# A change to a kernel

A Trainium2 kernel in raw Bass. Each change is traced through the code before it is run; then its result is given, and at the end why.

## The inputs

From the reference program:

~~~python
kernel_name = 'mk_flamingo_gated_d4_seqx_r8_aca9c9'
~~~

The reference program's inputs, by name, type and shape:

~~~text
x: float32 [16, 128, 128]
ctx_768: float32 [16, 77, 96]
g_xattn: float32 [4]
g_ffn: float32 [4]
L0_xattn_wq: float32 [128, 128]
L0_xattn_bq: float32 [128]
L0_xattn_wk: float32 [96, 128]
L0_xattn_bk: float32 [128]
L0_xattn_wv: float32 [96, 128]
L0_xattn_bv: float32 [128]
L0_xattn_wo: float32 [128, 128]
L0_xattn_bo: float32 [128]
L0_ffn_uzman_embeddings: float32 [8, 128]
L0_ffn_W1: float32 [8, 128, 512]
L0_ffn_b1: float32 [8, 512]
L0_ffn_W2: float32 [8, 512, 128]
L0_ffn_b2: float32 [8, 128]
L0_ffn_onbellek_durumu: float32 [8]
L1_xattn_Wq: float32 [128, 1024]
L1_xattn_Wk: float32 [96, 1024]
L1_xattn_Wv: float32 [96, 1024]
L1_xattn_Wo: float32 [1024, 128]
L1_xattn_bo: float32 [128]
L1_ffn_gate_w: float32 [128, 8]
L1_ffn_gate_b: float32 [8]
L1_ffn_expert_w: float32 [8, 128, 128]
L1_ffn_expert_b: float32 [8, 128]
L2_xattn_Wq: float32 [128, 128]
L2_xattn_bq: float32 [128]
L2_xattn_Wk: float32 [96, 128]
L2_xattn_bk: float32 [128]
L2_xattn_Wv: float32 [96, 128]
L2_xattn_bv: float32 [128]
L2_ffn_rms_w: float32 [128]
L2_ffn_gate_w: float32 [8, 128]
L2_ffn_W1: float32 [8, 128, 512]
L2_ffn_b1: float32 [8, 512]
L2_ffn_W2: float32 [8, 512, 128]
L2_ffn_b2: float32 [8, 128]
L3_xattn_Wq: float32 [128, 128]
L3_xattn_bq: float32 [128]
L3_xattn_Wk: float32 [96, 128]
L3_xattn_bk: float32 [128]
L3_xattn_Wv: float32 [96, 128]
L3_xattn_bv: float32 [128]
L3_xattn_Wo: float32 [128, 128]
L3_xattn_bo: float32 [128]
L3_ffn_W_fc: float32 [512, 128]
L3_ffn_ln_w: float32 [512]
L3_ffn_ln_b: float32 [512]
L3_ffn_W_proj: float32 [128, 512]
~~~

## The kernel

This version passes the check below. Parts that the changes do not touch are left out, as marked.

~~~python
from contextlib import ExitStack
import concourse.bass as bass
import numpy as np
from concourse import mybir
F32 = mybir.dt.float32
F32R = mybir.dt.float32r
U32 = mybir.dt.uint32
I32 = mybir.dt.int32
ALU = mybir.AluOpType
ACT = mybir.ActivationFunctionType
AX = mybir.AxisListType
P = 128
B = 16
# ... lines 14 to 18 left out
NG = B // GB
# ... lines 20 to 22 left out
HG = 4
# ... lines 24 to 37 left out
C_MASK = 128
C_PAD = C_MASK + HG
C_UP = C_PAD + P
# ... lines 41 to 50 left out
NCONST = C_IOTA + 32
def constants():
    c = np.zeros((P, NCONST), np.float32)
    c[:, C_ID:C_ID + P] = np.eye(P)
    for j in range(HG):
        c[:, C_MASK + j] = (np.arange(P) % 32) // D8 == j
        c[:, C_PAD + 32 * j + D8 * j:C_PAD + 32 * j + D8 * j + D8] = 1
# ... lines 58 to 70 left out
def build(nc, a, out):
    ctx = ExitStack()
    with ctx:
# ... lines 74 to 77 left out
        ps = ctx.enter_context(nc.psum_tensor("banks", [P, 8, 512], F32))
# ... lines 79 to 90 left out
        const = place("const", [P, NCONST])
        x = place("x", [P, B, D])
# ... lines 93 to 98 left out
        chi = place("chi", [P, B, SP], F32R)
        clo = place("clo", [P, B, SP], F32R)
# ... lines 101 to 107 left out
        idn = const[:, C_ID:C_ID + P]
# ... lines 109 to 145 left out
        pT = [place(f"pT{i}", [P, 4, 512], F32, lregion) for i in range(2)]
# ... lines 147 to 151 left out
        ctok = nc.alloc_sbuf_tensor_at("ctok", [SK, B, DC], F32, offset=wregion[0])
# ... lines 153 to 206 left out
        rr8 = place("rr8", [P, P], F32, s)
        oT8 = place("oT8", [P, P], F32, s)
        s = [sa, s[1]]
        oT = place("oT", [P, C1, P], F32, s)
# ... lines 211 to 219 left out
        ld = sems("loaded", "const", "x", "xrest", "ctx", "gate", "a", "r", "l1raw", "b", "l3")
        su = sems("setup", "zero", "rows", "hi", "lo", "tanh", "pe", "scratch", "plink", "vlink", "blank")
        fr = sems("front", "var", "rstd", "shift", "xn", "xt", "hi", "lo")
        h8 = sems("heads8", "w", "pads", "kst", "qst", "kmm", "khi", "klo", "kin", "kbd", "qmm", "qhi", "qlo", "qin", "vmm", "v",
                  "s", "max", "nt", "nq", "st", "exp", "o", "oT", "y", "x", "b")
# ... lines 225 to 228 left out
        h64 = sems("heads64", "qmm", "kmm", "vmm", "q", "k", "v", "s", "sub", "exp", "rden",
                   "prob", "t", "pT", "o", "oT", "y", "x")
# ... lines 231 to 241 left out
        def done(kind):
            return {"h8": (h8.x, B), "ff": (mo.x, 2), "h64": (h64.x, B), "mx": (mx.x, NG),
# ... lines 244 to 275 left out
        class Link:
            def __init__(self, eng, s_):
                self.eng, self.sem, self.n = eng, s_, 0
            def mark(self, ins):
                self.n += 1
                ins.then_inc(self.sem, 1)
            def wait(self, back=0):
                assert self.n > back
                self.eng.wait_ge(self.sem, self.n - back)
            def link(self, ins):
                self.mark(ins)
                self.wait()
        @block.sync
        def _(sp):
# ... lines 290 to 323 left out
            def experts(run):
# ... lines 325 to 340 left out
                if run == 0:
                    sp.wait_ge(h8.st, 4 * (B - GB))
# ... lines 343 to 385 left out
            sp.dma_start(const[:, :], a["const"]).then_inc(ld.const, 16)
# ... lines 387 to 393 left out
            sp.dma_start(x[:, GB:B, :], xd[:, GB:B, :]).then_inc(ld.xrest, 16)
# ... lines 395 to 456 left out
        def _(pool):
            def rsqrt_front(n):
# ... lines 459 to 463 left out
                pool.tensor_tensor(rstd[:, :], vv[:, :], const[:, C_HALF:C_HALF + GB], ALU.pow).then_inc(fr.rstd, 1)
# ... lines 465 to 471 left out
            def keys(run, b):
                g, T = b // GB, b + B * run
# ... lines 474 to 478 left out
                m = const[0:96, C_MASK:C_MASK + HG].unsqueeze(1).unsqueeze(3).to_broadcast([96, HG, HG, SP])
                pool.tensor_tensor(kbd[b % NB8][0:96, :, :, :].bitcast(F32R), kb, m, ALU.mult).then_inc(h8.kbd, 1)
            def token_roots(hh):
                pool.wait_ge(mo.var, hh + 1)
                pool.tensor_tensor(rstd8[:, :], vv8[:, :], const[:, C_HALF:C_HALF + HT], ALU.pow).then_inc(mo.rstd, 1)
            def length_roots(hh):
                pool.wait_ge(mo.nn, hh + 1)
                pool.tensor_tensor(rs[:, 1, :], rs[:, 0, :], const[:, C_PLUS:C_PLUS + HT], ALU.pow).then_inc(mo.rn, 1)
# ... lines 487 to 490 left out
            def heads8(run, phase):
                rows = a_raw[:, 4 * P:5 * P]
                for b in range(B):
                    if b + 2 < B:
# ... lines 495 to 503 left out
                    if run == 0 and b == 4:
                        pool.wait_ge(mo.w_ss, 1)
                        pool.tensor_tensor(emb_s[:, 1:2], emb_s[:, 0:1], const[0:E, C_PLUS:C_PLUS + 1], ALU.pow)\
# ... lines 507 to 538 left out
            pool.wait_ge(ld.const, 16)
# ... lines 540 to 620 left out
            for i in range(2):
                pool.memset(pT[i][:, :, :], 0.0)
            scratch8()
            collect(2)
            rsqrt_front(6 * NG)
            rsqrt_front(6 * NG + 1)
            keys(1, 0)
            keys(1, 1)
            collect(3)
            heads8(1, 6)
            for g in range(NG):
                if g < NG - 2:
                    rsqrt_front(g + 7 * NG + 2)
                pool.wait_ge(fr.xn, upto(g + 7 * NG))
                if g == 0:
                    pool.wait_ge(tn.w, 5)
                xt = x[:, GB * g:GB * g + GB, :]
                pool.tensor_tensor(xt, xt, cb[:, :].unsqueeze(1).to_broadcast([P, GB, D]), ALU.add).then_inc(tn.cb, 1)
                pool.wait_ge(tn.var, g + 1)
                pool.tensor_tensor(tv[:, 3, :], tv[:, 2, :], const[:, C_HALF:C_HALF + GB], ALU.pow).then_inc(tn.rstd, 1)
        @block.scalar
        def _(act):
            def copy(o_, i_, **kw):
                return act.activation(o_, i_, ACT.Copy, **kw)
            def scaled(gn, n):
                act.wait_ge(fr.shift, shifts(n))
                for t in range(GB):
                    ins = act.activation(xn[:, t, :], x[:, gn * GB + t, :], ACT.Identity, bias=mb[:, t:t + 1],
                                         scale=rstd[:, t:t + 1])
                ins.then_inc(fr.xn, 1)
            def front(n):
                if n in DROPPED:
                    return
                act.wait_ge(fr.xt, upto(n))
                if n in PLAIN:
                    copy(xT[n % 2], ps[:, 7, :]).then_inc(fr.lo, 1)
                else:
                    copy(xhi[:, :], ps[:, 7, :]).then_inc(fr.hi, 1)
            def attend(hs, G, scale, outputs, own_values):
                def exps(i, units):
                    for u in units:
                        act.wait_ge(hs.sub, 4 * (4 * G + i) + u + 1)
                        e_ = sh[i % 2][:, u, :, :].rearrange("p h t -> p (h t)")
                        act.activation(e_, e_, ACT.Exp, scale=scale).then_inc(hs.exp, 1)
                for i in range(GB + 2):
                    if i >= 2:
                        outputs(G, i - 2)
                    if i < GB:
                        exps(i, (0, 1))
                    if i == 0:
                        own_values(G, 0)
                        if G == 0:
                            front(2 * NG + 1)
                    if 1 <= i <= GB:
                        for u in range(4):
                            act.wait_ge(hs.t, 4 * (4 * G + i - 1) + u + 1)
                            copy(prob[0:SK, u, :], ps[0:SK, 2 + u, :]).then_inc(hs.pT, 1)
                    if i < GB:
                        exps(i, (2, 3))
                    if i == 0:
                        own_values(G, 1)
            def key_hi(run, g):
                act.wait_ge(h8.kmm, g + NG * run + 1)
                if g + NG * run >= 2:
                    act.wait_ge(h8.kst, 16 * (g + NG * run - 1))
                copy(kc[:, g % 2, 0, :], ps[:, 2 + g % 2, 0:GB * SP]).then_inc(h8.khi, 1)
            def pick_rows(run, first=0, last=NB8):
                act.wait_ge(h8.pads, 16 * (run + 1))
                for i in range(first, last):
                    ins = copy(kbd[i][96:P, :, :, :].rearrange("p u j t -> p (u j t)").bitcast(F32R),
                               k[1][96:P, :, :, :].rearrange("p u b t -> p (u b t)"))
                if last == NB8:
                    ins.then_inc(su.rows, 1)
            def heads8(run, phase):
                bq = a_raw[:, 5 * P:5 * P + 1]
                def query_hi(g):
                    G = g + NG * run
                    act.wait_ge(h8.qmm, G + 1)
                    if G:
                        act.wait_ge(h8.qin, 16 * 3 * G)
                    act.activation(qc[:, 0, :], ps[:, 7, :], ACT.Identity, bias=bq).then_inc(h8.qhi, 1)
                def own_values(g, bank):
                    G = g + NG * run
                    act.wait_ge(h8.vmm, G + 1)
# ... lines 705 to 711 stand in the diff
                        ins = copy(blocks, ps[0:SK, bank, b * P:b * P + P].rearrange("p (u j d) -> p u j d", u=4, j=HG))
                    ins.then_inc(h8.v, 1)
                def exps(b, units):
                    T = b + B * run
                    for u in units:
                        act.wait_ge(h8.st, 4 * T + u + 1)
# ... lines 718 to 724 stand in the diff
                    act.wait_ge(h8.nt, b + B * run + 1)
                    copy(q[b // GB % 2][96:P, :, b % GB, :].bitcast(F32R), ps[96:P, 6, 0:P].unsqueeze(1).to_broadcast([32, HG, P]))\
                        .then_inc(h8.nq, 1)
                if run == 0:
                    key_hi(0, 0)
                    pick_rows(0, 0, 1)
                query_hi(0)
                if run == 0:
                    for g in range(1, NG):
                        context(g)
                    pick_rows(0, 1)
                own_values(0, 0)
                for g in range(2 if run else 1, NG):
                    key_hi(run, g)
                    if run == 0 and g == 1:
                        scaled(1, 1)
                if run == 0:
                    act.wait_ge(ld.gate, 32)
                    act.activation(tg[:, :, :], tg[:, :, :], ACT.Tanh).then_inc(su.tanh, 1)
                front(NG * phase + 1)
                shift(0)
                for b in range(B):
                    g = b // GB
                    exps(b, (0, 1))
                    if b % GB == 3 and g < NG - 1 and NG * phase + g + 2 in ON_ACT:
                        scaled((g + 2) % NG, NG * phase + g + 2)
                    if b % GB == 0 and g < NG - 1:
                        query_hi(g + 1)
                    exps(b, (2, 3))
                    if b + 1 < B:
                        shift(b + 1)
                    if b % GB == 2 and g < NG - 1:
                        own_values(g + 1, 7)
                    if b % GB == 3 and g < NG - 1:
                        front(NG * phase + g + 2)
                    if run == 0 and b in (11, 12):
                        turned(0, b - 11)
                    if run == 0 and b == 15:
                        tanh(0)
            def turned(hh, a_):
                if hh and a_ == 0:
                    act.wait_ge(mo.r, hh)
                act.wait_ge(mo.turn, 2 * hh + a_ + 1)
                if hh >= 2:
                    copy(xT8[:, a_, :], ps[:, routed(hh)[a_], :], scale=rmsw[:, 0:1]).then_inc(mo.xT, 1)
                else:
                    copy(xT8[:, a_, :], ps[:, routed(hh)[a_], :]).then_inc(mo.xT, 1)
            def tanh(hh):
                act.wait_ge(mo.d, hh + 1)
                t_ = (rt[:, 3, :, :], rt[:, 2, :, :]) if hh >= 2 else (rs[:, 9, :], rs[:, 8, :])
                act.activation(t_[0], t_[1], ACT.Tanh, scale=0.5).then_inc(mo.tanh, 1)
            def experts(run, func):
                def hidden(T):
                    act.wait_ge(mo.h, T + 1)
                    act.wait_ge(wup_in[T % NW], 16 * (T // NW + 1))
                    if T >= 3:
                        act.wait_ge(mo.o, T - 2)
                    for c in range(NC_HID):
                        ins = act.activation(hT[T % 3][:, c, :], ps[:, T % 2, c * P:c * P + P], func,
                                             bias=wup[T % NW][:, HID + c:HID + c + 1])
                    ins.then_inc(mo.act, 1)
                if run:
                    tanh(2)
                turned(2 * run + 1, 0)
                turned(2 * run + 1, 1)
                tanh(2 * run + 1)
                for h in range(2):
                    hh = 2 * run + h
                    for i in range(TILES[run]):
                        hidden(BASE[hh] + i)
                        if hh == 1 and i in (5, 6, 12, 13):
                            j = (5, 6, 12, 13).index(i)
                            act.wait_ge(h64.qmm, j // 2 + 1)
                            copy(folded(0, j), ps[0:DC, 2 + j % 2, :].rearrange("p (c d) -> p c d", c=4)).then_inc(su.hi, 1)
                        if hh == 3 and 4 <= i < 6:
                            key_hi(1, i - 4)
                        if hh == 3 and i == 8:
                            pick_rows(1)
                        if hh == 3 and i == 14:
                            scaled(0, 6 * NG)
# ... lines 805 to 807 left out
            def heads64():
# ... lines 809 to 821 left out
                def outputs(g, b):
                    for half in range(2):
                        act.wait_ge(h64.o, 2 * (4 * g + b) + half + 1)
                        copy(oT[:, 4 * half:4 * half + 4, :].rearrange("p c t -> p (c t)"), ps[:, 6 + half, :])\
                            .then_inc(h64.oT, 1)
# ... lines 827 to 916 left out
        def _(pe):
# ... lines 918 to 931 left out
            def attend(hs, G, scores, own_values, values, project, prepare=None):
                for i in range(GB + 2):
# ... lines 934 to 945 left out
                    if 1 <= i <= GB:
                        for u in range(4):
                            if u == 2 and i >= 2:
                                project(G, i - 2)
                            if u % 2 == 0:
                                pe.wait_ge(hs.prob, 2 * (4 * G + i - 1) + u // 2 + 1)
                            if i >= 2:
                                pe.wait_ge(hs.pT, n - 8 + u + 1)
                            for h_ in range(4):
                                ins = pe.transpose(ps[0:SK, 2 + u, h_ * P:h_ * P + P], sh[(i - 1) % 2][:, u, h_, :], idn)
                            ins.then_inc(hs.t, 1)
                    if i < GB:
                        for u in (2, 3):
                            pe.wait_ge(hs.sub, n + u - 1)
                            scores(G, i, u).then_inc(hs.s, 1)
                    if i == 0:
                        own_values(G, 1)
                    if 1 <= i <= GB:
                        if i >= 2:
                            pe.wait_ge(hs.x, 4 * G + i - 1)
                        values(G, i - 1)
            def keys8(run, g):
                G = NG * run + g
                if g == 0:
                    pe.wait_ge(h8.w, run + 1)
                    if run:
                        pe.wait_ge(mo.xb, 8)
                if g >= 2:
                    pe.wait_ge(h8.klo, G - 1)
                if run == 0:
                    pe.wait_ge(su.lo, g + 1)
                split3(ps[:, 2 + g % 2, 0:GB * SP], tuple(w_[0:K1, 1, :] for w_ in w8),
                       tuple(c_[0:K1, GB * g:GB * g + GB, :].rearrange("p b t -> p (b t)") for c_ in (chi, clo)))\
                    .then_inc(h8.kmm, 1)
            def heads8(run, phase):
                G0, T0 = NG * run, B * run
                def queries(g):
                    pe.wait_ge(fr.lo, upto(g + NG * phase))
                    split3(ps[:, 7, :], tuple(w_[:, 0, :] for w_ in w8), xs).then_inc(h8.qmm, 1)
                def own_values(g, bank):
                    if g:
                        pe.wait_ge(h8.qlo, G0 + g + 1)
                    for b in range(GB):
                        ins = split3(ps[0:SK, bank, b * P:b * P + P],
                                     tuple(c_[0:K1, GB * g + b, 0:SK] for c_ in (chi, clo)),
                                     tuple(w_[0:K1, 2, :] for w_ in w8))
                    ins.then_inc(h8.vmm, 1)
                def next_front(g):
                    if g:
                        pe.wait_ge(h8.v, G0 + g)
                    else:
                        pe.wait_ge(h8.qlo, G0 + 1)
                    front(NG * phase + g + 1)
                def scores(b, pair):
                    T, q_ = T0 + b, q[b // GB % 2]
                    if pair == 0 and b % GB == 0:
                        pe.wait_ge(h8.qin, 16 * 3 * (G0 + b // GB + 1))
                    if pair == 0:
                        pe.wait_ge(h8.kbd, T + 1)
                    if T or pair:
                        pe.wait_ge(h8.max, 2 * T + pair)
                    for i in range(2):
                        ins = pe.matmul(ps[:, i, 0:HG * SP], q_[0:96, 2 * pair + i, b % GB, :].bitcast(F32R),
                                        kbd[b % NB8][0:96, 2 * pair + i, :, :].rearrange("p j t -> p (j t)").bitcast(F32R),
                                        start=True, stop=True)
                    ins.then_inc(h8.s, 1)
                def turn_max(b):
                    T = T0 + b
                    pe.wait_ge(h8.max, 2 * T + 2)
                    if T:
                        pe.wait_ge(h8.nq, T)
                    pe.transpose(ps[:, 6, 0:P], nm8[:, :], idn).then_inc(h8.nt, 1)
                def shifted(b, units):
                    T, q_ = T0 + b, q[b // GB % 2]
                    for u in units:
                        if u == 0:
                            pe.wait_ge(h8.nq, T + 1)
                        if 4 * T + u >= 2:
                            pe.wait_ge(h8.exp, 4 * T + u - 1)
                        for j in range(HG):
                            ins = pe.matmul(ps[0:SK, 2 + u % 2, j * P:j * P + P], kbd[b % NB8][:, u, j, 0:SK].bitcast(F32R),
                                            q_[:, u, b % GB, :].bitcast(F32R), start=True, stop=True)
                        ins.then_inc(h8.st, 1)
# ... lines 1029 to 1042 stand in the diff
                        for j in range(HG):
                            at = (b % GB) * 512 + u * P + 32 * j
                            ins = pe.matmul(ps[32 * j:32 * j + 32, 4 + b % 2, 0:P], vp[b // GB % 2][:, at:at + 32],
                                            pT[b % 2][:, u, j * P:j * P + P], start=(u == 0), stop=(u == 3))
                    ins.then_inc(h8.o, 1)
                def project(b):
                    pe.wait_ge(h8.oT, T0 + b + 1)
                    o_ = ps[:, 4 + b % 2, 2 * P:3 * P]
                    pe.matmul(o_, oT8[:, :], a_raw[:, 3 * P:4 * P], start=True, stop=True).then_inc(h8.y, 1)
                if run == 0:
                    keys8(0, 0)
                queries(0)
                if run == 0:
                    for g in range(1, NG):
                        context(g)
                own_values(0, 0)
                for g in range(2 if run else 1, NG):
                    keys8(run, g)
                next_front(0)
                pe.wait_ge(su.rows, run + 1)
                pe.wait_ge(su.scratch, 3 if run else 1)
                pe.wait_ge(h8.klo, G0 + NG)
                pe.wait_ge(h8.v, G0 + 1)
                scores(0, 0)
                scores(0, 1)
                turn_max(0)
                for b in range(B + 2):
                    g = b // GB
                    if b + 1 < B:
                        scores(b + 1, 0)
                    if b < B:
                        shifted(b, (0, 1))
                    if 1 <= b <= B:
                        sums(b - 1)
                    if b % GB == 0 and g < NG - 1:
                        queries(g + 1)
                    if b >= 2:
                        project(b - 2)
                    if b + 1 < B:
                        scores(b + 1, 1)
                    if b < B:
                        shifted(b, (2, 3))
                    if 1 <= b <= B:
                        values(b - 1)
                    if b + 1 < B:
                        turn_max(b + 1)
                    if b % GB == 2 and g < NG - 1:
                        if run and g == 2:
                            pe.wait_ge(tn.w, 1)
                        if run == 0 and g == 1:
                            pe.wait_ge(mo.w, 1)
                        own_values(g + 1, 7)
                    if b % GB == 3 and g < NG - 1:
                        next_front(g + 1)
                    if run == 0 and b == 5:
                        gate_rows(0)
                    if run == 0 and b in (11, 12):
                        turn(0, b - 11)
                    if run == 0 and b == 13:
                        logits(0)
                    if run == 0 and b == B:
                        ranks(0)
                    if run and b == 9:
                        ternary_scale()
                    if run and b == 13:
                        ternary_means()
                    if run and b == B:
                        pe.wait_ge(tn.w, 2)
                        pe.wait_ge(h8.max, 2 * (T0 + B))
                        hidden3(0)
                        pe.wait_ge(tn.w, 5)
                        front(NG * phase + NG + 1)
            def gate_rows(run):
                n_ = E if run else 2 * E
                if run:
                    pe.wait_ge(ld.r, 16 * 9)
                else:
                    pe.wait_ge(mo.w_ss, 2)
                    pe.wait_ge(h8.qlo, 3)
                for j in range(n_ // E):
                    ins = pe.transpose(ps[:, 6 if run else 7, 8 * j:8 * j + E], emb[2 * run][:, 2 * j, :],
                                       const[0:E, C_ID:C_ID + E])
# ... lines 1125 to 1144 left out
            def ranks(hh):
# ... lines 1146 to 1148 left out
                pe.matmul(o_, const[:, C_TRI:C_TRI + P], asg[:, 0, 4:5 + HT, :].rearrange("p t e -> p (t e)"),
                          start=True, stop=False)
                pe.matmul(o_, const[:, C_ONE:C_ONE + P], asg[:, 1, 3:4 + HT, :].rearrange("p t e -> p (t e)"),
# ... lines 1152 to 1243 left out
            def heads64():
# ... lines 1245 to 1286 left out
                def values(g, b):
                    for c in range(C1):
                        if c % 2 == 0:
                            pe.wait_ge(h64.pT, 4 * (4 * g + b) + c // 2 + 1)
# ... lines 1291 to 1297 left out
                def project(g, b):
                    pe.wait_ge(ld.l1raw, 96)
                    pe.wait_ge(h64.oT, 2 * (4 * g + b) + 2)
                    for c in range(C1):
                        ins = pe.matmul(ps[:, 6, 0:P], oT[:, c, :], wo1[:, c, :], start=(c == 0), stop=(c == C1 - 1))
# ... lines 1303 to 1310 left out
                def first_units(between):
                    pe.wait_ge(h64.sub, 4 * B)
# ... lines 1313 to 1349 left out
            def head128():
# ... lines 1351 to 1356 left out
                for g in range(NG + 1):
# ... lines 1358 to 1382 left out
                    if g:
                        pe.wait_ge(h1.nT, g)
                        for b in range(GB):
                            o_ = ps[0:SK, 5, b * P:b * P + P]
                            pe.matmul(o_, k2[i][:, b, 0:SK], q2[i][:, b * P:b * P + P], start=True, stop=False)
                            ins = pe.matmul(o_, const[0:GB, C_SELB + b * SK:C_SELB + b * SK + SK], nT2[:, :],
# ... lines 1389 to 1410 left out
            def ternary_scale():
                pe.wait_ge(tn.sum, 1)
                pe.wait_ge(h8.qlo, NG + 3)
                pe.matmul(ps[:, 7, 0:2], const[:, C_ONE:C_ONE + P], ta[:, 8:10], start=True, stop=True)\
                    .then_inc(tn.gamma, 1)
            def ternary_means():
                pe.wait_ge(tn.w, 3)
                pe.wait_ge(fr.lo, upto(7 * NG))
                for c in range(NC_HID):
                    pe.matmul(ps[:, 7, 0:P], const[:, C_ONE:C_ONE + P], wl[:, c, :],
# ... lines 1421 to 1425 left out
            def ternary():
                def outputs(g):
# ... lines 1428 to 1439 left out
                    for t in range(GB):
                        bank, at = 4 + t // 2, t % 2 * 256 + D + 1
                        ins = pe.matmul(ps[:, bank, at:at + 1], gs[:, 2, t * P:t * P + P], const[:, C_ONE:C_ONE + 1],
# ... lines 1443 to 1451 left out
            pe.wait_ge(ld.const, 16)
            pe.wait_ge(ld.ctx, 16)
            def context(g):
                for b in range(GB):
                    ins = pe.transpose(ps[0:DC, 3 + g, b * SP:b * SP + SK], ctok[:, GB * g + b, :],
                                       const[0:SK, C_ID:C_ID + SK])
# ... lines 1458 to 1470 left out
        def _(dve):
# ... lines 1472 to 1474 left out
            def along(col, n=E):
                return const[:, col:col + n].unsqueeze(1).to_broadcast([P, GB, n])
            def group(t_, g, w=1):
                return t_[:, bass.ds(g, w), :]
            def front_a(gn, n):
# ... lines 1480 to 1483 left out
                for t in range(GB):
                    lk.mark(dve.bn_stats(st[:, t, :], x[:, bass.ds(gn * GB + t, 1), :].rearrange("p o d -> p (o d)")))
                lk.wait()
                for t in range(GB):
                    lk.mark(dve.bn_aggr(mv[:, t, 0:2], st[:, t, :]))
                if n - 1 in ON_ACT:
                    dve.wait_ge(fr.shift, shifts(n - 1))
                lk.wait()
                if n in ON_ACT:
                    dve.tensor_reduce(nmean[:, :].unsqueeze(2), mv[:, :, 0:1], AX.X, ALU.add, negate=True)
                dve.tensor_reduce(vv[:, :].unsqueeze(2), mv[:, :, 1:3], AX.X, ALU.add).then_inc(fr.var, 1)
            def front_b(gn, n):
                if n in DROPPED or n in ON_ACT:
                    return
                dve.wait_ge(fr.rstd, upto(n))
                if n in PLAIN and n - 1 in PLAIN:
                    dve.wait_ge(fr.xt, upto(n - 1))
                for t in range(GB):
                    ins = dve.tensor_scalar(xn[:, t, :], x[:, bass.ds(gn * GB + t, 1), :].rearrange("p o d -> p (o d)"),
                                            mv[:, t, 0:1], rstd[:, t:t + 1], ALU.subtract, ALU.mult)
                ins.then_inc(fr.xn, 1)
            def front_c(n):
                if n in DROPPED or n in PLAIN:
                    return
                dve.wait_ge(fr.hi, split_upto(n))
                dve.tensor_tensor(xlo[:, :], ps[:, 7, :], f32(xhi[:, :]), ALU.subtract).then_inc(fr.lo, 1)
            def add_to_x(tile_, w, in_, scalar, s_):
                xt = x[:, bass.ds(tile_, w), :].rearrange("p o d -> p (o d)")
                dve.scalar_tensor_tensor(out=xt, in0=in_, scalar=scalar, in1=xt, op0=ALU.mult, op1=ALU.add).then_inc(s_, 1)
            def attend(hs, G, add, folded_keys, between, prepare=None):
                for i in range(GB + 2):
                    if i == GB:
                        between()
                    if i < GB:
                        n = 4 * (4 * G + i)
                        for pair in range(2):
                            for u in (2 * pair, 2 * pair + 1):
                                dve.wait_ge(hs.s, n + u + 1)
                                s_ = ps[:, u % 2, 0:4 * SP].rearrange("p (h t) -> p h t", h=4)[:, :, 0:SK]
                                lk.mark(dve.tensor_reduce(top_s[:, 4 * u:4 * u + 4].unsqueeze(2), s_, AX.X, ALU.max))
                            for u in (2 * pair, 2 * pair + 1):
                                s_ = ps[:, u % 2, 0:4 * SP].rearrange("p (h t) -> p h t", h=4)[:, :, 0:SK]
                                lk.wait(back=1 - u % 2)
                                dve.tensor_tensor(sh[i % 2][:, u, :, :], s_,
                                                  top_s[:, 4 * u:4 * u + 4].unsqueeze(2).to_broadcast([P, 4, SK]),
                                                  ALU.subtract).then_inc(hs.sub, 1)
                            if pair == 0 and i >= 2:
                                add(G, i - 2)
                            if i == 0 and G < NG - 1:
                                folded_keys(G + 1, pair)
                            dve.wait_ge(hs.exp, n + 2 * pair + 2)
                            e_ = sh[i % 2][:, 2 * pair:2 * pair + 2, :, :].rearrange("p u h t -> p (u h) t")
                            lk.link(dve.tensor_reduce(den[:, 8 * pair:8 * pair + 8].unsqueeze(2), e_, AX.X, ALU.add))
                            dve.reciprocal(rd[i % 2][:, 8 * pair:8 * pair + 8], den[:, 8 * pair:8 * pair + 8])\
                               .then_inc(hs.rden, 1)
                    else:
                        if i > GB and prepare:
                            prepare(lambda: add(G, i - 2))
                        else:
                            add(G, i - 2)
            def heads8_weights(run):
                dve.wait_ge(ld.a, 16 * (run + 1))
                w_ = a_raw[:, 0:3 * P].rearrange("p (j n) -> p j n", j=3)
                lk.link(dve.tensor_copy(w8[0][:, :, :], w_))
                dve.tensor_tensor(w8[1][:, :, :], w_, f32(w8[0][:, :, :]), ALU.subtract).then_inc(h8.w, 1)
            def key_lo(run, g):
                dve.wait_ge(h8.khi, g + NG * run + 1)
                dve.tensor_tensor(kc[:, g % 2, 1, :], ps[:, 2 + g % 2, 0:GB * SP], f32(kc[:, g % 2, 0, :]), ALU.subtract)\
                   .then_inc(h8.klo, 1)
            def heads8(run, phase, between=None):
                layer = 3 * run
                G0, T0 = NG * run, B * run
                bq = a_raw[:, 5 * P:5 * P + 1]
                def query_lo(g):
                    dve.wait_ge(h8.qhi, G0 + g + 1)
                    dve.scalar_tensor_tensor(out=qc[:, 1, :], in0=ps[:, 7, :], scalar=bq, in1=f32(qc[:, 0, :]),
                                             op0=ALU.add, op1=ALU.subtract).then_inc(h8.qlo, 1)
                def maxima(b, pair):
                    dve.wait_ge(h8.s, 2 * (T0 + b) + pair + 1)
                    s_ = ps[:, 0:2, 0:HG * SP].rearrange("p u (j t) -> p u j t", j=HG)[:, :, :, 0:SK]
                    m_ = nm8[:, 96 + 8 * pair:104 + 8 * pair].rearrange("p (u j) -> p u j", u=2).unsqueeze(3)
# ... lines 1565 to 1575 stand in the diff
                        dve.wait_ge(h8.b, 2 * G0 + b // GB + 1)
                    add_to_x(b, 1, ps[:, 4 + b % 2, 2 * P:3 * P], tg[:, 0, layer:layer + 1], h8.x)
                if run == 0:
                    key_lo(0, 0)
                query_lo(0)
                if run == 0:
                    dve.wait_ge(ld.xrest, 16)
                    front_a(1, NG * phase + 1)
                    for g in range(1, NG):
                        context_lo(g)
                    front_b(1, NG * phase + 1)
                for g in range(2 if run else 1, NG):
                    key_lo(run, g)
                if run == 0:
                    dve.wait_ge(su.tanh, 1)
                dve.wait_ge(su.scratch, 3 if run else 1)
                maxima(0, 0)
                maxima(0, 1)
                for b in range(B + 2):
                    g = b // GB
                    n = NG * phase + g + 1
                    if b % GB == 0 and g < NG:
                        front_c(n)
                    if b + 1 < B:
                        maxima(b + 1, 0)
                    if b % GB == 3 and g < NG - 1 + run:
# ... lines 1602 to 1607 stand in the diff
                        query_lo(g + 1)
                    if b == 2 and between:
                        between()
                        wait_done(dve, "ff", 2)
                    if run and b in (6, 10, 11, 12, 14):
                        ternary_weights((6, 10, 11, 12, 14).index(b))
                    if b % GB == 2 and g < NG - 1 + run:
                        front_a((g + 2) % NG, n + 1)
                    if run == 0 and b == 6:
                        gate_rows(0)
                    if 1 <= b <= B:
                        normalise(b - 1)
                    if run == 0:
                        first_route(b)
            def over8(ap, n=E):
                return ap.unsqueeze(2).to_broadcast([P, HT, n])
            def along8(col, n=E):
                return const[:, col:col + n].unsqueeze(1).to_broadcast([P, HT, n])
            R = [rt[:, i, :, :] for i in range(12)]
            S = [rs[:, i, :] for i in range(12)]
            def first_best(s_, best, hit, tie, one):
                lk.link(dve.tensor_reduce(best, s_, AX.X, ALU.max))
                lk.link(dve.tensor_tensor(hit, s_, over8(best), ALU.is_equal))
                lk.link(dve.tensor_tensor(hit, hit, along8(C_DOWN), ALU.mult))
                lk.link(dve.tensor_reduce(tie, hit, AX.X, ALU.max))
                lk.link(dve.tensor_tensor(one, hit, over8(tie), ALU.is_equal))
            def stats8(hh, a_):
                for t in range(GB * a_, GB * a_ + GB):
                    lk.mark(dve.bn_stats(st8[:, t, :], x[:, HT * (hh % 2) + t, :]))
            def variance8(hh):
                lk.wait()
                for t in range(HT):
                    lk.mark(dve.bn_aggr(mv8[:, t, 0:2], st8[:, t, :]))
                lk.wait()
                if hh >= 2:
                    dve.tensor_scalar(vv8[:, :], mv8[:, :, 1], 1.0 + 1e-6, 1e-11, ALU.mult, ALU.add).then_inc(mo.var, 1)
                else:
                    dve.tensor_reduce(vv8[:, :].unsqueeze(2), mv8[:, :, 1:3], AX.X, ALU.add).then_inc(mo.var, 1)
            def norm8(hh, a_):
                dve.wait_ge(mo.rstd, hh + 1)
                if hh >= 2:
                    dve.wait_ge(mo.scat, moves(hh - 1))
                for t in range(GB * a_, GB * a_ + GB):
                    ins = dve.tensor_scalar(xn8[hh % 2][:, t, :], x[:, HT * (hh % 2) + t, :], mv8[:, t, 0:1],
                                            rstd8[:, t:t + 1], ALU.subtract, ALU.mult)
                ins.then_inc(mo.xn, 1)
                if a_ == 0 and hh < 2:
                    lk.link(dve.tensor_tensor(S[2], mv8[:, :, 1], rstd8[:, :], ALU.mult))
                    dve.scalar_tensor_tensor(out=S[0], in0=S[2], scalar=float(D), in1=rstd8[:, :],
                                             op0=ALU.mult, op1=ALU.mult).then_inc(mo.nn, 1)
            def running_counts():
                lk.link(dve.tensor_tensor(asg[:, 1, 4:4 + HT, :], asg[:, 0, 4:4 + HT, :], asg[:, 0, 3:3 + HT, :], ALU.add))
                lk.link(dve.tensor_tensor(asg[:, 2, 4:4 + HT, :], asg[:, 1, 4:4 + HT, :], asg[:, 1, 2:2 + HT, :], ALU.add))
                dve.tensor_tensor(asg[:, 1, 4:4 + HT, :], asg[:, 2, 4:4 + HT, :], asg[:, 2, 0:HT, :], ALU.add).then_inc(mo.asg, 1)
            def route_top2(hh, part):
                if part == 0:
                    dve.wait_ge(mo.r, hh + 1)
                    o_ = ps[:, routed(hh)[0], 0:HT * 16].rearrange("p (t e) -> p t e", e=16)
                    lk.mark(dve.tensor_copy(R[2], o_[:, :, 0:E]))
                    lk.mark(dve.tensor_copy(R[1], o_[:, :, E:2 * E]))
                    dve.wait_ge(mo.rn, hh + 1)
                    lk.link(dve.tensor_scalar(S[4], S[1], 1e-8, None, ALU.add))
                    lk.link(dve.reciprocal(S[5], S[4]))
                    lk.link(dve.tensor_tensor(R[0], R[1], over8(S[5]), ALU.mult))
                    lk.mark(dve.tensor_tensor(R[1], R[0], rowb[0][:, :].unsqueeze(1).to_broadcast([P, HT, E]), ALU.add))
                elif part == 1:
                    lk.link(dve.tensor_reduce(S[6], R[2], AX.X, ALU.min))
                    lk.link(dve.tensor_tensor(R[3], R[2], over8(S[6]), ALU.is_equal))
                    lk.link(dve.tensor_tensor(R[4], R[3], along8(C_UP), ALU.mult))
                    lk.link(dve.tensor_reduce(S[7], R[4], AX.X, ALU.max))
                    lk.link(dve.tensor_tensor(R[5], R[4], over8(S[7]), ALU.is_equal))
                    lk.link(dve.scalar_tensor_tensor(out=R[6], in0=R[5], scalar=-1e30, in1=R[1], op0=ALU.mult,
                                                     op1=ALU.add))
                elif part == 2:
                    first_best(R[6], S[10], R[7], S[11], R[9])
                else:
                    lk.link(dve.scalar_tensor_tensor(out=R[10], in0=R[9], scalar=-3e30, in1=R[6], op0=ALU.mult,
                                                     op1=ALU.add))
                    first_best(R[10], S[6], R[3], S[7], R[11])
                    dve.tensor_tensor(S[8], S[6], S[10], ALU.subtract).then_inc(mo.d, 1)
                    lk.link(dve.tensor_tensor(asg[:, 0, 4:4 + HT, :], R[9], R[11], ALU.add))
                    running_counts()
            def weigh_top2(hh, gate):
                w_ = share[hh % 2]
                dve.wait_ge(mo.tanh, hh + 1)
                lk.mark(dve.tensor_scalar(S[2], S[9], 0.5, 0.5, ALU.mult, ALU.add))
                lk.link(dve.tensor_scalar(S[3], S[9], -0.5, 0.5, ALU.mult, ALU.add))
                lk.mark(dve.tensor_scalar(w_[0][:, :], S[3], gate, None, ALU.mult))
                lk.link(dve.tensor_scalar(w_[1][:, :], S[2], gate, None, ALU.mult))
                lk.mark(dve.tensor_tensor(R[7], R[9], over8(w_[0][:, :]), ALU.mult))
# ... lines 1698 to 1710 left out
            def weigh_top1(hh, gate):
                w_ = share[hh % 2]
                dve.wait_ge(mo.tanh, hh + 1)
                lk.mark(dve.tensor_scalar(R[6], R[3], 1.0, None, ALU.add))
                lk.link(dve.tensor_scalar(R[7], R[3], -1.0, 1.0, ALU.mult, ALU.add))
                lk.link(dve.reciprocal(R[8], R[7]))
                lk.link(dve.tensor_tensor(R[4], R[6], R[8], ALU.mult))
                lk.link(dve.tensor_reduce(S[2], R[4], AX.X, ALU.add))
                lk.link(dve.reciprocal(S[3], S[2]))
                lk.link(dve.tensor_scalar(w_[0][:, :], S[3], gate, None, ALU.mult))
                dve.tensor_tensor(cw8[:, :, :], R[9], over8(w_[0][:, :]), ALU.mult).then_inc(mo.c, 1)
            def slots(hh):
# ... lines 1723 to 1727 left out
                lk.link(dve.tensor_tensor(cmp_, total.unsqueeze(2).to_broadcast([P, E, E]),
                                          const[:, C_FULL:C_FULL + E].unsqueeze(1).to_broadcast([P, E, E]), ALU.is_gt))
                lk.link(dve.tensor_reduce(tiles_, cmp_, AX.X, ALU.add))
                lk.link(dve.tensor_tensor(prod, tiles_.unsqueeze(1).to_broadcast([P, E, E]),
                                          const[:, C_BELOW:C_BELOW + E * E].rearrange("p (a b) -> p a b", a=E), ALU.mult))
                lk.link(dve.tensor_reduce(off, prod, AX.X, ALU.add))
                lk.mark(dve.tensor_tensor(end, off, tiles_, ALU.add))
# ... lines 1735 to 1737 left out
                for k_, one, tmp, sl_ in ((0, R[9], R[0], S[4]), (1, R[11], R[1], S[5]))[:chosen(hh)]:
                    lk.mark(dve.tensor_tensor(tmp, one, start[:, :, :], ALU.mult))
                lk.wait()
                for k_, one, tmp, sl_ in ((0, R[9], R[0], S[4]), (1, R[11], R[1], S[5]))[:chosen(hh)]:
                    lk.mark(dve.tensor_reduce(sl_, tmp, AX.X, ALU.add))
                lk.wait()
# ... lines 1744 to 1749 left out
                lk.link(dve.tensor_tensor(ahead, const[0:1, C_IOTA:C_IOTA + nt].unsqueeze(2).to_broadcast([1, nt, E]),
# ... lines 1751 to 1764 left out
            def gate_lengths(part):
# ... lines 1766 to 1770 left out
                else:
                    dve.wait_ge(mo.w_rt, 1)
                    lk.link(dve.tensor_scalar(emb_s[:, 2:3], emb_s[:, 1:2], 1e-8, None, ALU.add))
                    lk.link(dve.reciprocal(emb_s[:, 3:4], emb_s[:, 2:3]))
# ... lines 1775 to 1801 left out
            def experts(run):
# ... lines 1803 to 1841 left out
                def combine(hh, k_, a_):
# ... lines 1843 to 1846 left out
                    for t in range(GB * a_, GB * a_ + GB):
                        xt = x[:, HT * (hh % 2) + t, :]
                        if k_:
                            lk.wait(back=7)
# ... lines 1851 to 1854 left out
                        else:
                            lk.mark(ins)
# ... lines 1857 to 1947 left out
            def mixed_weights(g):
# ... lines 1949 to 1951 left out
                lk.link(dve.reciprocal(MS[2], MS[1]))
                lk.mark(dve.tensor_tensor(gate_at(g, 3), gate_at(g, 2), over(MS[2]), ALU.mult))
# ... lines 1954 to 1958 left out
                lk.link(dve.reciprocal(MS[6], MS[5]))
# ... lines 1960 to 1964 left out
            def mixed():
                def weighted(g, t0):
                    for e in range(4):
                        for t in (t0, t0 + 1):
                            if e == 0:
                                dve.wait_ge(mx.o, 8 * g + 2 * t + 2)
                            else:
                                lk.wait(back=0 if e == 3 and t > t0 else 1)
# ... lines 1973 to 1976 left out
                            if e < 3:
                                lk.mark(ins)
# ... lines 1979 to 1999 left out
            def head128():
                def outputs(g):
                    for i in range(2):
                        dve.wait_ge(h1.o, 2 * g + i + 1)
                        lk.mark(dve.reciprocal(rden[:, 2 * i:2 * i + 2].unsqueeze(2),
                                               ps[:, (6, 4)[i], 0:2 * (D + 1)].rearrange("p (b d) -> p b d", b=2)[:, :, D:D + 1]))
                    lk.wait()
# ... lines 2007 to 2041 left out
            def ternary_weights(part):
# ... lines 2043 to 2049 left out
                if part == 1:
# ... lines 2051 to 2053 left out
                    lk.mark(dve.tensor_scalar(ta[:, 12:14], ta[:, 10:12], 0.5, None, ALU.mult))
# ... lines 2055 to 2073 left out
            def ternary():
                front_c(7 * NG + 1)
                for g in range(NG):
# ... lines 2077 to 2088 left out
                    lk.mark(dve.tensor_scalar(tv[:, 0, :], sum_, 1.0 / HID, None, ALU.mult))
# ... lines 2090 to 2104 left out
            lk.mark(dve.memset(mv[:, :, 2:3], 1e-5))
            lk.mark(dve.memset(mv8[:, :, 2:3], 1e-5))
            for i in range(2):
                ins = dve.memset(pT[i][:, :, :], 0.0)
            ins.then_inc(su.blank, 1)
            dve.wait_ge(ld.const, 16)
# ... lines 2111 to 2129 left out
def kernel(**inputs):
# ... lines 2131 to 2170 left out
    given["const"] = constants()
# ... lines 2172 to 2174 left out
    o = nc.dram_tensor("out_0", (B, P, D), F32, kind="ExternalOutput").ap()
# ... lines 2176 to 2183 left out
~~~

## The check

Each version is built for the chip and then run in the instruction-level simulator with its race detector on. The run must end, and the outputs must be finite and agree with the reference within bounds. A version can fail by a data race, a semaphore race, a deadlock, NaN or inf, wrong values, a read of memory that it has not written, or a refusal by the build. The simulator fills memory that was never written with NaN and refuses most reads of bytes that still belong to an earlier tile.

## Change 1, to the kernel above

~~~diff
--- before.py
+++ after.py
@@ -705,7 +705,7 @@
                     if g == 0:
                         act.wait_ge(su.scratch, 3 if run else 1)
                     if g >= 2:
-                        act.wait_ge(h8.o, 4 * (G - 1))
+                        act.wait_ge(h8.o, 8 * (G - 1))
                     for b in range(GB):
                         blocks = vp[g % 2][0:SK, b * 512:b * 512 + 4 * (P + D8)].rearrange("p (u w) -> p u w", u=4)
                         blocks = blocks[:, :, 0:P].rearrange("p u (j w) -> p u j w", j=HG)[:, :, :, 0:D8]
@@ -718,7 +718,7 @@
                         if T == 0 and u == 0:
                             act.wait_ge(su.blank, 1)
                         if u == 0 and T >= 2:
-                            act.wait_ge(h8.o, T - 1)
+                            act.wait_ge(h8.o, 2 * (T - 1))
                         act.activation(pT[b % 2][0:SK, u, :], ps[0:SK, 2 + u % 2, :], ACT.Exp, scale=D8 ** -0.5)\
                            .then_inc(h8.exp, 1)
                 def shift(b):
@@ -1029,14 +1029,17 @@
                 def sums(b):
                     T = T0 + b
                     pe.wait_ge(h8.exp, 4 * T + 4)
-                    if T >= 2:
-                        pe.wait_ge(h8.x, T - 1)
+                    if b == B - 1:
+                        pe.wait_ge(h8.oT, T)
                     for u in range(4):
                         for j in range(HG):
-                            pe.matmul(ps[32 * j:32 * j + 32, 4 + b % 2, P:2 * P],
-                                      const[:, C_PAD + 32 * u:C_PAD + 32 * u + 32],
-                                      pT[b % 2][:, u, j * P:j * P + P], start=(u == 0), stop=(u == 3))
+                            ins = pe.matmul(ps[32 * j:32 * j + 32, 6, P:2 * P],
+                                            const[:, C_PAD + 32 * u:C_PAD + 32 * u + 32],
+                                            pT[b % 2][:, u, j * P:j * P + P], start=(u == 0), stop=(u == 3))
+                    ins.then_inc(h8.o, 1)
                 def values(b):
+                    if T0 + b >= 2:
+                        pe.wait_ge(h8.x, T0 + b - 1)
                     if b % GB == 0:
                         pe.wait_ge(h8.v, G0 + b // GB + 1)
                     for u in range(4):
@@ -1565,11 +1568,14 @@
                     dve.tensor_reduce(m_, s_, AX.X, ALU.max, negate=True).then_inc(h8.max, 1)
                 def normalise(b):
                     T = T0 + b
-                    dve.wait_ge(h8.o, T + 1)
-                    lk.link(dve.reciprocal(rr8[:, :], ps[:, 4 + b % 2, P:2 * P]))
+                    lk.wait()
+                    dve.wait_ge(h8.o, 2 * T + 2)
                     if T:
                         dve.wait_ge(h8.y, T)
                     dve.tensor_tensor(oT8[:, :], ps[:, 4 + b % 2, 0:P], rr8[:, :], ALU.mult).then_inc(h8.oT, 1)
+                def reciprocals(b):
+                    dve.wait_ge(h8.o, 2 * (T0 + b) + 1)
+                    lk.mark(dve.reciprocal(rr8[:, :], ps[:, 6, P:2 * P]))
                 def add(b):
                     dve.wait_ge(h8.y, T0 + b + 1)
                     if b % GB == 0:
@@ -1602,6 +1608,8 @@
                         front_b((g + 2) % NG, n + 1)
                     if b >= 2:
                         add(b - 2)
+                    if 1 <= b <= B:
+                        reciprocals(b - 1)
                     if b + 1 < B:
                         maxima(b + 1, 1)
                     if b % GB == 0 and g < NG - 1:
~~~

### Trace

1. The diff, in order.
 - ACT `own_values`: the `h8.o` threshold goes from 4*(G-1) to 8*(G-1).
 - ACT `exps`: the `h8.o` threshold goes from T-1 to 2*(T-1).
 - PE `sums`: the target moves from bank 4+b%2 to bank 6, columns 128:256. The `h8.x` wait goes, an `h8.oT` wait is added for b=15, and the last matmul increments `h8.o`.
 - PE `values`: gains the `h8.x` wait.
 - DVE `normalise`: loses the reciprocal, begins with `lk.wait()`, and waits for `h8.o` 2T+2.
 - DVE `reciprocals`: new. It reads bank 6 and writes `rr8`.
 - DVE loop: `reciprocals(b - 1)` sits after `add(b - 2)` and before `maxima(b + 1, 1)`.

2. `h8.o` counts. PE issues sums(b-1), then values(b-1), in every iteration 1..16, each with one increment. After sums of T the value is 2T+1, and after values it is 2T+2. Both come from PE, whose matmuls complete in program order, so no wait can be met by a different pair. `reciprocals` asks 2T+1 and `normalise` asks 2T+2.
 ACT exp at T=2 asks 2, which is values(0), the last reader of pT[0]. At T=16 it asks 30, values(14). At T=31 it asks 60, values(29).
 `own_values` with G=2 asks 8, values(3), the last user of vp[0]. G=7 asks 48, tile 23, the end of group 5. All match the old meaning. No other `h8.o` wait is printed.

3. Does `sums` overwrite a turned maximum that ACT still has to read? turn_max(b) writes `ps[:, 6, 0:P]` at the end of PE iteration b-1. ACT copies `ps[96:P, 6, 0:P]` and increments `h8.nq`. In iteration b, `shifted(b, (0, 1))` waits `pe.wait_ge(h8.nq, T + 1)` and stands before `sums(b - 1)`. At b=1, nq≥2 precedes sums(0). At b=16 there is no shifted, but shifted(15) already waited for nq 16. The ACT read is over before each sums.

4. Can the next turn_max collide with the DVE reciprocal? The PSUM page of the Trainium skill counts any two engines on one bank and quadrant as a collision, reads against reads included. turn_max(b+1) waits for `h8.max` 2(T+1)+2, which only maxima(b+1, 1) supplies. On DVE that follows reciprocals(b-1) in the same iteration. The queue is strict FIFO, and an op that follows without overlap does not start until the pipe empties, so the PSUM read is over. For b=1, turn_max(2) needs max≥6, after reciprocals(0). For b=14, turn_max(15) needs 32, after reciprocals(13). The ACT read of bank 6 comes only after that turn_max, so the ACT and DVE reads are apart too.

5. Can sums(b) overwrite row sums not yet read? sums(1) in iteration 2 follows turn_max(2), hence reciprocals(0). sums(14) in iteration 15 follows turn_max(15), hence reciprocals(13). sums(15) in iteration 16 has no turn_max(16) before it, and that hole is where the new wait stands: `h8.oT` ≥ T0+15 is normalise(14), which follows reciprocals(14). Exact.

6. Last reader. reciprocals(15) may still run when PE goes on in iteration 16. project(15) in iteration 17 waits `h8.oT` T0+16, which covers it, so later stages see a free bank. In between, PE issues project(14) on bank 4, values(15) on bank 5, and ranks(0) or hidden3(0) and front. front uses bank 7, as the ACT copy from `ps[:, 7, :]` shows. hidden3 is guarded by `h8.max`, which fits the score banks, but its target is left out. The target of `ranks` is also left out, so bank 6 there stays open.
 The banks of `turn(0, ...)` are left out too.

7. Accumulation bits. `start=(u == 0)` clears bank 6 in quadrant j only, and the four j use distinct quadrants. No transpose into bank 6 falls inside the group. turn_max's data in columns 0:128 needs no bits once ACT has it. In bank 4+b%2, values starts its own group and project uses columns 256:384 afterwards; the groups never interleave. All four u write each row, with operands and start and stop flags unchanged, so the reciprocal input is as before.

8. The moved `h8.x` wait. values(b) writes bank 4+b%2, last read by normalise(b-2) and add(b-2). `h8.x` ≥ T-1 means that add is over. T=2 asks 1, add(0). `sums` no longer touches that bank and needs no such wait. project(b-2) follows its own `h8.oT` wait.

9. `rr8`. The reciprocal is marked on `lk`, and `normalise` opens with `lk.wait()` for the newest mark, which includes it even when front_a or weight work adds marks between. The next reciprocal comes after normalise, as a write after a read: the `add` just before it waits for `h8.y`, and the `project` behind that count had waited for that normalise's `h8.oT`. At b=2 `rr8` now stays live across `between()`, whose body is left out. Its first write is still in iteration 1, after the `su.scratch` wait. `oT8` keeps the `h8.y` wait.

10. Is there a cycle? DVE iteration b: add(b-2) needs project(b-2), and reciprocals(b-1) needs sums(b-1). In PE iteration b, sums precedes project; sums needs exp 4T+4 of the previous tile and nq of tile b, both from earlier turns. maxima(b+1, 1) needs scores(b+1, 1), whose own wait is for maxima(b+1, 0), earlier on DVE.
 ACT's query_hi between its two exp pairs needs queries(g+1), which stands after sums(b-1) and does not need exps(b, (2, 3)).
 sums(15) needs normalise(14), which needs values(14) and project(13), both in PE iteration 15. No cycle is found.

11. Legality: DVE reads one PSUM input and writes SBUF, and 128 fp32 columns stay in one bank.

12. Forecast. The riskiest new access is the row-sum region of bank 6 against turn_max. It is closed by `pe.wait_ge(h8.max, 2 * T + 2)` with reciprocals ahead of maxima(b+1, 1), and at the tail by `pe.wait_ge(h8.oT, T)`. What remains is the unprinted bank of `ranks` and the other left-out bodies. No printed line yields a fault, so the version is expected to pass.

Verdict before the run: it passes the check (chance of passing: 82 in 100).

### Result

The version passed the check. It also gave the right result on a Trainium2 chip.

## Why change 1 passed

A near version failed with a data race:

~~~text
PsumBankConflict: PSUM bank conflict (core 0): PE WRITE(banks) and the earlier DVE READ(banks) both use PSUM bank 6, partitions 0-31, and nothing orders them: the earlier instruction is DVE instruction #188 and engine PE is only synchronized with DVE instructions through #175.
Prior Instruction I-11984 : DVE Reciprocal wait:S[heads8_o]>=29 out=[dt.float32@rr8_175_set:[[128, 128], [1, 128]]] in=[dt.float32@banks_set+3200:[[4096, 128], [1, 128]]]  update:S[setup_vlink]++1
[cut]
~~~

From that version to this one:

~~~diff
--- before.py
+++ after.py
@@ -1030,4 +1030,6 @@
                     T = T0 + b
                     pe.wait_ge(h8.exp, 4 * T + 4)
+                    if b == B - 1:
+                        pe.wait_ge(h8.oT, T)
                     for u in range(4):
                         for j in range(HG):
~~~

The weak place is the single row-sum region in bank 6, columns 128:256. PE rewrites it in `sums` while DVE reads it in `reciprocals`. The PSUM page of the Trainium skill counts two engines on one bank and quadrant at the same time as a collision.

For tiles 1 to 14 of a run, `turn_max` supplies the order. Its `pe.wait_ge(h8.max, 2 * T + 2)` is met only by `maxima(b + 1, 1)`, which DVE issues after `reciprocals(b - 1)`. So `sums(b)` in PE iteration b+1 comes after `reciprocals(b - 1)`.

`sums(15)` is different. DVE issues no maxima in iteration 15, and PE has no `turn_max(16)`. The line that orders it is `if b == B - 1: pe.wait_ge(h8.oT, T)`. In run 0 it asks 15, which is normalise(14), and that follows the reciprocal.

The near version lacks exactly these two lines. Its message shows a Reciprocal waiting for `heads8_o>=29`; 29 = 2*14+1, so it is reciprocals(14). Its input offset 3200 = 6*512+128 is the row-sum region. The PE write on partitions 0-31 is likely the j=0 matmul of `sums(15)`; the message does not name it. PE knew DVE only through #175, and the read is #188. `project(14)`, which waits for the same `h8.oT` count, comes after `sums(15)`.

The trace in hindsight. The forecast was right. Step 5 decided it: it found the missing turn_max(16) and matched it to the `h8.oT` wait, the very lines the near version lacks.

Step 4 is overstated: "does not start until the pipe empties". The Vector page adds that a next op that is not held starts earlier, and reciprocal and maxima both start in quadrant 0 for input and output. What carries the order is the strict FIFO and the completion increment on `h8.max`.

Steps 6 and 9 left the bodies of `ranks`, `hidden3`, the turn helpers and `between()` open. The pass settles that they raise no conflict in the simulator; the matching chip output reported agrees.

To carry over. When a double-buffered PSUM region becomes a single one, find for each rewrite the wait that follows the previous reader, and check the last trip separately, where a wait made by look-ahead work no longer occurs.
